# A change to a kernel

A Trainium2 kernel in raw Bass. Each change is traced through the code before it is run; then its result is given, and at the end why.

## The inputs

From the reference program:

~~~python
kernel_name = 'mk_lm_tower_d1_tok_ids1024_r4_4f51e9'
~~~

The reference program's inputs, by name, type and shape:

~~~text
x: int32 [8, 256]
L0_tok_level_emb: float32 [32, 256]
L0_attn_Wq: float32 [256, 256]
L0_attn_bq: float32 [256]
L0_attn_Wk: float32 [256, 256]
L0_attn_bk: float32 [256]
L0_attn_Wv: float32 [256, 256]
L0_attn_bv: float32 [256]
L0_attn_Wo: float32 [256, 256]
L0_attn_bo: float32 [256]
L0_attn_Er: float32 [512, 16]
L0_ffn_norm1_w: float32 [256]
L0_ffn_norm2_w: float32 [256]
L0_ffn_wq: float32 [256, 256]
L0_ffn_wk: float32 [256, 256]
L0_ffn_wv: float32 [256, 256]
L0_ffn_wo: float32 [256, 256]
L0_ffn_router_w: float32 [256, 8]
L0_ffn_sh_gate: float32 [256, 512]
L0_ffn_sh_up: float32 [256, 512]
L0_ffn_sh_down: float32 [512, 256]
L0_ffn_e_gate: float32 [8, 256, 512]
L0_ffn_e_up: float32 [8, 256, 512]
L0_ffn_e_down: float32 [8, 512, 256]
~~~

## The kernel

This version passes the check below. Parts that the changes do not touch are left out, as marked.

~~~python
import concourse.bass as bass
from concourse import mybir
from contextlib import ExitStack
F32 = mybir.dt.float32
F32R = mybir.dt.float32r
BF16 = mybir.dt.bfloat16
I32 = mybir.dt.int32
U32 = mybir.dt.uint32
ALU = mybir.AluOpType
ACT = mybir.ActivationFunctionType
AX = mybir.AxisListType
B, S, D = 8, 256, 256
T = B * S
H, DK = 16, 16
L = 32
E, F = 8, 512
P = 128
# ... lines 18 to 25 left out
SLOTS = len(LEFT)
KP = SLOTS * DK
L3 = 3 * L
HG = 4
NG = H // HG
BP = 4
NQUAD = B // BP
# ... lines 33 to 35 left out
COLS = NG * BP * QI * HG
PADV = 32
RB = 3
KR = KP + 1
# ... lines 40 to 50 left out
class Chain:
    def __init__(self, eng, sem):
        self.eng, self.sem, self.base, self.k, self.trip, self.per = eng, sem, 0, 0, None, 0
# ... lines 54 to 58 left out
    def __call__(self, ins, apart=None):
        ins.then_inc(self.sem, 1)
        self.k += 1
        done = self.base + self.k
        self.eng.wait_ge(self.sem, done if self.trip is None else self.trip * self.per + done)
        if apart is not None:
            self.eng.sem_inc(apart)
def build_program(nc, a, outs):
    ctx = ExitStack()
    with ctx:
        def sem(name):
            return ctx.enter_context(nc.semaphore(name))
        def kept(name, shape, dt):
            return ctx.enter_context(nc.sbuf_tensor(name, shape, dt))
        g = Shared()
        g.sem = sem
# ... lines 75 to 87 left out
        g.s_sw, g.s_zd = sem("shared_w"), sem("zeroed")
        g.s_ld = [sem("fa_load" + n) for n in names(LOADS)]
        g.s_w = sem("ex_w")
        def kept_right(name, shape):
            return ctx.enter_context(nc.sbuf_tensor(name, shape, F32, side="right"))
        with ExitStack() as mid:
            g.OT = mid.enter_context(nc.sbuf_tensor("OT", [P, NT, NG, P], F32))
            with ExitStack() as upper:
                g.QK = upper.enter_context(nc.sbuf_tensor("QK", [KR, RB, 2, H, S], BF16))
                with ExitStack() as low:
                    def lo(name, shape, dt):
                        return low.enter_context(nc.sbuf_tensor(name, shape, dt))
# ... lines 100 to 103 left out
                    g.OHX = lo("OHX", [P, B, S, HG], BF16)
                    g.OHT = lo("OHT", [P, 2, B, L], F32)
                    g.ErT = lo("ErT", [KP, 2 * S], BF16)
                    g.QT = lo("QT", [P, NG, KP], BF16)
# ... lines 108 to 118 left out
def split(eng, do, src, rest, rest2, out):
    do(eng.tensor_copy(out[0], src))
    do(eng.tensor_tensor(rest, src, out[0], ALU.subtract))
    do(eng.tensor_copy(out[1], rest))
    do(eng.tensor_tensor(rest2, rest, out[1], ALU.subtract))
    do(eng.tensor_copy(out[2], rest2))
def tables(nc, g, a):
    sem, ps = g.sem, g.ps
    s_in = [sem("in_" + n) for n in ("tok", "tab", "w", "er", "id", "wo", "bias", "dump", "const")]
    s_ohb, s_ohx = ([sem("tab_" + n + k) for k in names(2)] for n in ("codes", "onehot"))
    s_dve, s_pool = sem("tab_dve"), sem("tab_pool")
    s_lv, s_lvp, s_oh, s_sq, s_ln, s_keep, s_proj, s_sp, s_turn, s_qkTc, s_ac, s_made, s_idb, s_rs = (
        sem("tab_" + n) for n in "levels levelsB onehot3 square norm kept proj split turned qkTc ac made idb rstd".split())
    with ExitStack() as c:
        def sb(n, sh, dt):
            return c.enter_context(nc.sbuf_tensor("t_" + n, sh, dt))
        tok, tokf = sb("tok", [B, S], I32), sb("tokf", [B, S], F32)
        acc, Dl, nD, rD, zer = (sb(n, [B, S], F32) for n in ("acc", "Dl", "nD", "rD", "zer"))
        lev, selB = sb("lev", [B, S], BF16), sb("selB", [B, B, P], BF16)
        sel, lvl, code = sb("sel", [B, B, P], F32), sb("lvl", [L3, 1], F32), sb("code", [P, 2], F32)
        h4, lev4, iotaL = sb("h4", [B, HG], F32), sb("lev4", [B, S, HG], BF16), sb("iotaL", [P, L], F32)
        sq, one = sb("sq", [P, 2, 512], F32), sb("one", [P, 1], F32)
# ... lines 141 to 149 left out
        KT = sb("KT", [P, NG, KP], BF16)
        qkT = sb("qkT", [KP, 2, H, L], BF16)
# ... lines 152 to 159 left out
        TILES = 2 * B
        CUT = 6
        OWN = (range(0, CUT), range(CUT, TILES))
        levT = ps[:, 4].bitcast(BF16)[:, 512:512 + 2 * B]
        with nc.Block() as block:
# ... lines 165 to 179 left out
            def _(act):
# ... lines 181 to 199 left out
                copy(g.ErT[:], ps[0:KP, 4].bitcast(BF16)[:, 0:512]).then_inc(s_keep, 1)
                one_hot(4)
                act.wait_ge(s_turn, 2)
                for n in range(2):
                    copy(qkT[:, n].rearrange("p h l -> p (h l)"), ps[0:KP, 5 + n].bitcast(BF16)[:, 0:512]).then_inc(s_qkTc, 1)
# ... lines 205 to 209 left out
            def _(pool):
# ... lines 211 to 220 left out
                split(G, do, er[:], e1[:], e2[:], [x[:] for x in eparts])
# ... lines 222 to 230 left out
                split(G, do, rr[:], rr1[:], rr2[:], [rparts[:, n] for n in range(3)])
# ... lines 232 to 234 left out
            def _(dve):
# ... lines 236 to 263 left out
                V.scalar_tensor_tensor(lev4[:], lev[:].unsqueeze(2).to_broadcast([B, S, HG]), float(HG), h4[:].unsqueeze(1).to_broadcast([B, S, HG]),
# ... lines 265 to 269 left out
                split(V, do, tab[:], r1[:], r2[:], [x[:] for x in parts])
# ... lines 271 to 288 left out
                split(V, do, ac[:], a1[:], a2[:], [g.ACP[:, :, n * L:(n + 1) * L] for n in range(3)])
                dve.wait_ge(s_ac, 2)
                do(V.tensor_tensor(g.OHT[:].rearrange("p j b l -> p (j b) l"), iotaL[:].unsqueeze(1).to_broadcast([P, 2 * B, L]),
                                   levT.unsqueeze(2).to_broadcast([P, 2 * B, L]), ALU.is_equal))
# ... lines 293 to 295 left out
            def _(pe):
# ... lines 297 to 304 left out
                for n in range(2):
                    for k in range(HG):
# ... lines 307 to 320 left out
                def codes(k, x):
# ... lines 322 to 326 left out
                    mm(ps[:, 2 * k + x % 2], selB[:, c0 // (S * HG)], lev4[:].rearrange("b s h -> b (s h)")[:, c0 % (S * HG):c0 % (S * HG) + 512],
# ... lines 328 to 338 left out
                for n in range(4):
                    last = nc.tensor.transpose(ps[0:KP, 4].bitcast(BF16)[:, n * P:(n + 1) * P], EP[:, n].rearrange("p s d -> p (s d)"), g.identB[:])
# ... lines 341 to 343 left out
                for n, t in enumerate((g.QT, KT)):
                    for k in range(NG):
                        last = nc.tensor.transpose(ps[0:KP, 5 + n].bitcast(BF16)[:, k * P:(k + 1) * P], t[:, k], g.identB[:])
# ... lines 347 to 353 left out
                for h in range(H):
                    last = mm(ps[(h % HG) * L:(h % HG + 1) * L, 7, (h // HG) * L:(h // HG + 1) * L], qkT[:, 0, h], qkT[:, 1, h], start=True, stop=True,
# ... lines 356 to 358 left out
                for j in range(2):
                    last = nc.tensor.transpose(levT[:, j * B:(j + 1) * B], lev[:, j * P:(j + 1) * P], g.identB[0:B, 0:B])
# ... lines 361 to 364 left out
def level_attention(nc, g):
    sem, ps = g.sem, g.ps
    (s_evac, s_mx, s_tr, s_m, s_qp, s_qb, s_ap, s_ab, s_w, s_ws, s_pv, s_ot) = (
        sem("la_" + n) for n in "evac halfmax turned max q_made q_kept a_made a_kept sums sums_kept out out_kept".split())
    s_built, s_ready, s_exp = ([sem("la_" + n + k) for k in names(2)] for n in ("built", "ready", "exp"))
    s_end = [sem("la_end" + k) for k in names(2)]
    s_ones = sem("la_ones")
# ... lines 372 to 382 left out
    with ExitStack() as c:
        def sb(n, sh, dt):
            return c.enter_context(nc.sbuf_tensor("la_" + n, sh, dt))
        def flat(x, pattern):
            return x[:].rearrange(pattern)
        QB = flat(g.V2, "p t h d -> p (t h d)")[:, 0:2 * NG * BP * CH * HG // 2].bitcast(BF16)[0:KP].rearrange(
            "p (f g b i h) -> p f g b i h", f=2, g=NG, b=BP, i=CH)
        AQ = flat(g.XS, "p t d -> p (t d)")[:, 0:2 * NG * BP * CH * HG // 2].bitcast(BF16)[0:L3].rearrange(
            "p (f g b i h) -> p f g b i h", f=2, g=NG, b=BP, i=CH)
        WS = flat(g.HS, "p t d -> p (t d)").rearrange("p (r g h i) -> p r g h i", r=2, g=NG, h=HG)
# ... lines 393 to 397 left out
        with nc.Block() as block:
# ... lines 399 to 406 left out
            def _(pool):
                for r in range(RB):
                    nc.gpsimd.memset(g.QK[KP:KR, r, 1].rearrange("p h t -> p (h t)"), -1.0).then_inc(s_ones, 1)
                pool.wait_ge(s_ones, RB)
            @block.tensor
            def _(pe):
                mm = nc.tensor.matmul
                def make_unit(u):
                    ch, grp = divmod(u, NG)
# ... lines 416 to 425 left out
                    mm(ps[0:KP, banks[0]], g.QT[:, grp], rhs, start=True, stop=True).then_inc(s_qp, 1)
                    if need > 0:
                        pe.wait_ge(s_ab, need)
                    mm(ps[0:L3, banks[1]], g.ACP[:, grp], rhs, start=True, stop=True).then_inc(s_ap, 1)
                def build(n, jh):
# ... lines 431 to 435 left out
                    if n >= 2:
                        pe.wait_ge(s_exp[jh], n - 1)
# ... lines 438 to 459 left out
                def sum_levels(y, jh):
                    quad, st = 2 * y // NS, y % PAIRS
                    pe.wait_ge(s_exp[jh], 2 * y + 2)
# ... lines 463 to 470 left out
                def weigh(r, x, kept):
# ... lines 472 to 477 left out
                    for k in range(2):
                        for h in range(HG):
                            grp = 2 * gp + k
                            last = mm(OUT[h * PADV:(h + 1) * PADV, k * P:(k + 1) * P], g.VT[b * L:(b + 1) * L, grp * HG + h],
                                      WS[b * L:(b + 1) * L, r % 2, grp, h], start=True, stop=True, skip_group_check=True)
                    last.then_inc(s_pv, 1)
                def weigh_late(b):
                    if b == 0:
                        pe.wait_ge(s_ws, (LATE + 1) * PER)
                        pe.wait_ge(s_exp[0], N)
                        pe.wait_ge(s_exp[1], N)
                    for grp in range(NG):
                        for h in range(HG):
                            last = mm(ps[h * PADV:(h + 1) * PADV, b, grp * P:(grp + 1) * P], g.VT[b * L:(b + 1) * L, grp * HG + h],
                                      WS[b * L:(b + 1) * L, LATE % 2, grp, h], start=True, stop=True, skip_group_check=True)
# ... lines 493 to 517 left out
            def _(act):
                def keep_unit(u):
                    ch, grp = divmod(u, NG)
                    bank = BANKS[u % 2][1] if u < FIRST else BANKS[0][1]
                    act.wait_ge(s_ap, u + 1)
                    nc.scalar.activation(AQ[:, ch % 2, grp].rearrange("p b i h -> p (b i h)"), ps[0:L3, bank], ACT.Copy).then_inc(s_ab, 1)
# ... lines 524 to 526 left out
                def keep_out(r, x):
                    b, gp = divmod(x, 2)
                    t = ((r // 2) * BP + b) * 2 + r % 2
                    act.wait_ge(s_pv, r * PIECES + x + 1)
# ... lines 531 to 534 left out
                for n in range(N):
# ... lines 536 to 539 left out
                    for jh in range(2):
                        act.wait_ge(s_ready[jh], n + 1)
                        nc.scalar.activation(PT[:, n // 2 % 2, jh, n % 2], ps[:, 2 * (n % 2) + jh], ACT.Exp, scale=QK_SCALE).then_inc(s_exp[jh], 1)
# ... lines 543 to 549 left out
            def _(dve):
                def keep_unit(u):
                    ch, grp = divmod(u, NG)
                    bank = BANKS[u % 2][0] if u < FIRST else BANKS[0][0]
                    dve.wait_ge(s_qp, u + 1)
                    nc.vector.tensor_copy(QB[:, ch % 2, grp].rearrange("p b i h -> p (b i h)"), ps[0:KP, bank]).then_inc(s_qb, 1)
# ... lines 556 to 559 left out
                def keep_sums(ch):
                    r, part = divmod(ch, PER)
                    dve.wait_ge(s_w, ch + 1)
                    nc.vector.tensor_copy(WS[:, r % 2, :, :, part * CH:(part + 1) * CH],
                                          ps[:, 5].rearrange("p (g i h) -> p g h i", g=NG, h=HG)).then_inc(s_ws, 1)
# ... lines 565 to 584 left out
def pe_turn_rows(nc, pe, g, s, i):
    if not first(i):
        pe.wait_ge(s.at, i)
    for k in range(GT):
        for grp in range(NG):
            last = nc.tensor.transpose(g.ps[:, k, grp * P:(grp + 1) * P], g.OT[:, i * GT + k, grp], g.identF[:])
# ... lines 591 to 615 left out
def head_buffers(g, c, nc, tag):
    def sb(n, sh):
        return c.enter_context(nc.sbuf_tensor(tag + n, sh, F32))
    s = Shared()
    s.AT, s.ATT, s.rec = sb("AT", [P, GT, D]), sb("ATT", [P, DC, GC]), sb("rec", [P, GT * H])
    s.rows, s.recip, s.at, s.att, s.attc = (g.sem(tag + n) for n in ("rows", "recip", "at", "att", "attc"))
    return s
def project(nc, g, a):
    sem, ps = g.sem, g.ps
    (s_h, s_hs, s_var, s_rs, s_x, s_ms, s_r2, s_hn, s_ht, s_htc, s_moved, s_v, s_vk, s_dv, s_half, s_apart) = (
        sem("pj_" + n) for n in "h hs var rs x ms r2 hn ht htc moved v vkept dve half apart".split())
    s_q, s_hi, s_r1, s_mi, s_lo = ([sem("pj_" + n + k) for k in "qk"] for n in ("made_", "high_", "rest_", "mid_", "low_"))
    s_st = [sem("pj_stored" + n) for n in names(2)]
    with ExitStack() as c:
        def sb(n, sh, dt):
            return c.enter_context(nc.sbuf_tensor("pj_" + n, sh, dt))
# ... lines 632 to 639 left out
        with nc.Block() as block:
# ... lines 641 to 735 left out
            def _(act):
# ... lines 737 to 741 left out
                def turned(i):
# ... lines 743 to 759 left out
                act_keep_att(nc, act, g, s, 1, s_h)
                def trip(t, ahead):
                    residual(t + 1)
                    turned(t)
                    if ahead:
                        act_keep_att(nc, act, g, s, t + 2, s_h)
                    for n in range(2):
                        high(t, n)
                    mid(t, 0)
                    value(t)
                    mid(t, 1)
                for t in range(GN - 2):
                    trip(t, True)
                trip(GN - 2, False)
                turned(GN - 1)
                for n in range(2):
                    high(GN - 1, n)
                value(GN - 1)
                for n in range(2):
                    mid(GN - 1, n)
            @block.vector
            def _(dve):
                V = nc.vector
                do = Chain(dve, s_dv)
                def rest(i, n):
                    dve.wait_ge(s_hi[n], i + 1)
                    if i:
                        dve.wait_ge(s_lo[n], i)
                    V.tensor_tensor(r1[:, n], ps[:, 5 + n], parts[:, i % 2, n, 0], ALU.subtract).then_inc(s_r1[n], 1)
                def moments(i):
                    dve.wait_ge(s_hs, i + 1)
                    for k in range(GT):
                        do(V.bn_stats(st[:, k], g.HS[:, bass.ds(i * GT + k, 1)].rearrange("p o d -> p (o d)")), s_apart)
                        do(V.bn_aggr(mv[:, k, 0:2], st[:, k]))
                    V.tensor_scalar(mv[:, :, 2], mv[:, :, 1], LN_EPS, None, ALU.add).then_inc(s_var, 1)
                def layer_norm(i):
                    dve.wait_ge(s_rs, i + 1)
                    do(V.tensor_tensor(mv[:, :, 6], mv[:, :, 3], mv[:, :, 3], ALU.mult))
                    do(V.tensor_tensor(mv[:, :, 6], mv[:, :, 6], mv[:, :, 1], ALU.mult))
                    V.tensor_scalar(mv[:, :, 4], mv[:, :, 6], RMS_EPS, None, ALU.add).then_inc(s_ms, 1)
                    for k in range(GT):
                        V.tensor_scalar(g.XS[:, bass.ds(i * GT + k, 1), 0:D], g.HS[:, bass.ds(i * GT + k, 1)], mv[:, k, 0:1], mv[:, k, 3:4],
                                        ALU.subtract, ALU.mult).then_inc(s_x, 1)
                def rms_norm(i):
                    dve.wait_ge(s_x, i * GT + GT)
                    dve.wait_ge(s_r2, i + 1)
                    if not first(i):
                        dve.wait_ge(s_ht, i)
                    for k in range(GT):
                        V.scalar_tensor_tensor(hn[:, k:k + 1], g.XS[:, bass.ds(i * GT + k, 1), 0:D], mv[:, k, 5:6], w1[:].unsqueeze(1),
                                               ALU.mult, ALU.mult).then_inc(s_hn, 1)
                for n in range(2):
                    V.memset(r1[0:1, n, 0:1], 0.0).then_inc(s_r1[n], 1)
                    dve.wait_ge(s_r1[n], 1)
                for i in range(2):
                    dve_divide_heads(nc, dve, g, s, i)
                moments(0)
                layer_norm(0)
                dve.wait_ge(s_moved, 64)
                rms_norm(0)
                def trip(t, ahead):
                    if ahead:
                        dve_divide_heads(nc, dve, g, s, t + 2)
                    moments(t + 1)
                    layer_norm(t + 1)
                    rest(t, 0)
                    rms_norm(t + 1)
                    rest(t, 1)
                for t in range(GN - 3):
                    trip(t, True)
                trip(GN - 3, True)
                trip(GN - 2, False)
                for n in range(2):
                    rest(GN - 1, n)
def load_packed(g, sp, u, slots=range(SLOTS)):
    b, half = divmod(u, 2)
    hs = slice(half * UNIT, (half + 1) * UNIT)
    src = g.qd.rearrange("k a (h d) t -> k a d h t", d=DK)
    for k, side in enumerate((LEFT, RIGHT)):
        for n in slots:
# ... lines 840 to 847 stand in the diff
    PAIRS = B * HP
    UP = UNIT // 2
    UNITS = 2 * B
# ... lines 851 to 863 stand in the diff
            b, grp = divmod(y, NG)
            return g.OT[:, 2 * b:2 * b + 2, grp], ps[:, 6 + y % 2, 0:S].rearrange("p (f i) -> p f i", f=2)
        with nc.Block() as block:
            @block.sync
            def _(sp):
                for u in range(4, UNITS):
                    sp.wait_ge(s_ld[u % LOADS], u // LOADS * LOADED)
                    if u >= 2 * RB:
                        sp.wait_ge(s_lg, (u - 2 * RB + 1) * UP)
                    load_packed(g, sp, u)
                for e in range(E):
                    sp.dma_start(g.WG[:, e], a["e_gate"][e].rearrange("(c p) f -> p c f", p=P)).then_inc(g.s_w, 16)
            @block.tensor
            def _(pe):
                mm = nc.tensor.matmul
                def scores(x):
                    b, h = divmod(x, H)
                    if h % UNIT == 0:
                        u = x // UNIT
                        pe.wait_ge(s_ld[u % LOADS], (u // LOADS + 1) * LOADED)
                    if x >= 2:
                        pe.wait_ge(s_max, x - 1)
                    for half in range(2):
                        last = mm(ps[:, h % 2, half * S:(half + 1) * S], QK[0:KP, b % RB, 0, h, half * P:(half + 1) * P], QK[0:KP, b % RB, 1, h],
                                  start=True, stop=True)
                    last.then_inc(s_sc, 1)
                def less_max(x):
# ... lines 891 to 897 stand in the diff
                        h = 2 * hp + k
                        for jh in range(2):
                            last = mm(ps[:, 2 + 2 * (x % 2) + k, jh * S:(jh + 1) * S], QK[:, b % RB, 1, h, jh * P:(jh + 1) * P], QK[:, b % RB, 0, h],
                                      start=True, stop=True)
                    last.then_inc(s_lg, 1)
                def weigh(y, jhs):
                    b, grp = divmod(y, NG)
                    if jhs[0] == 0:
                        if grp == 0:
                            pe.wait_ge(s_vs, b + 1)
                        pe.wait_ge(s_exp, 2 * y + 2)
                        if y >= 2:
                            pe.wait_ge(s_ot[y % 2], y // 2)
                    for jh in jhs:
                        for k in range(HG):
                            last = mm(ps[32 * k:32 * k + PADV, 6 + y % 2, 0:S],
                                      Vs[:, b % 2, jh, HG * grp + k], PT[:, y % 2, k, jh], start=jh == 0, stop=jh == 1, skip_group_check=True)
                    if jhs[-1] == 1:
                        last.then_inc(s_pv, 1)
                for x in range(2 * LEAD):
                    scores(x)
                for x in range(PAIRS):
                    ahead = 2 * (x + LEAD)
                    if ahead < B * H:
                        scores(ahead)
                    less_max(x)
                    if ahead < B * H:
                        scores(ahead + 1)
                    if x >= 2:
                        weigh(x // 2 - 1, (x % 2,))
                weigh(GROUPS - 1, (0, 1))
            @block.gpsimd
            def _(pool):
                pool.wait_ge(s_pad, 1)
                do = Chain(pool, s_pad)
# ... lines 933 to 951 stand in the diff
                    nc.scalar.activation(to, src, ACT.Copy).then_inc(s_ot[0], 1)
                for q in range(3):
                    max_row(q)
                for x in range(PAIRS):
                    act.wait_ge(s_lg, x + 1)
                    y = x // 2
                    if x % 2 == 0 and y >= 2:
                        act.wait_ge(s_pv, y - 1)
                    nc.scalar.activation(PT[:, y % 2, 2 * (x % 2):2 * (x % 2) + 2], ps[:, 2 + 2 * (x % 2):4 + 2 * (x % 2)].rearrange("p k (j i) -> p k j i", j=2),
                                         ACT.Exp, scale=QK_SCALE).then_inc(s_exp, 1)
                    if x % 2 == 0 and x // 2 + 3 < GROUPS:
                        max_row(x // 2 + 3)
                    if x % 4 == 3:
                        keep_out((x - 3) // 2)
            @block.vector
            def _(dve):
                def keep_out(y):
                    dve.wait_ge(s_pv, y + 1)
                    to, src = out_of(y)
                    nc.vector.tensor_copy(to, src).then_inc(s_ot[1], 1)
                def turn(q):
# ... lines 973 to 979 stand in the diff
                for x in range(B * H):
                    b, h = divmod(x, H)
                    dve.wait_ge(s_sc, x + 1)
                    grp, k = divmod(h, HG)
                    nc.vector.reduce_max(m[:, b % 2, grp, 2 * k:2 * k + 2], ps[:, h % 2].rearrange("p (f j) -> p f j", f=2), AX.X).then_inc(s_max, 1)
                    if x % HG == 1 and x > HG:
                        turn(x // HG - 1)
                    y = x // HG - 6
                    if x % 8 == 4 and y > 0:
                        keep_out(y)
                turn(GROUPS - 1)
                for y in range(B * H // HG - 5, GROUPS, 2):
                    keep_out(y)
def route(nc, g, a):
    sem, ps = g.sem, g.ps
    (s_in, s_h, s_x2, s_var, s_r2, s_hn, s_ht, s_htc, s_h2, s_lg, s_lgk, s_dv, s_half, s_kept, s_apart) = (
        sem("rt_" + n) for n in "in h x2 var r2 hn ht htc h2 logits lkept dve half kept apart".split())
    with ExitStack() as c:
        def sb(n, sh, dt):
            return c.enter_context(nc.sbuf_tensor("rt_" + n, sh, dt))
        s = head_buffers(g, c, nc, "rt_")
        st, mv, half = sb("st", [P, GT, 6], F32), sb("mv", [P, GT, 6], F32), sb("half", [P, GT], F32)
        X2, hn, hT = sb("X2", [P, GT, D], F32), sb("hn", [P, GT, D], F32), sb("hT", [P, DC, GC], F32)
        w2, W, rw = sb("w2", [P, D], F32), sb("W", [P, DC, D], F32), sb("rw", [P, DC, E], F32)
        with nc.Block() as block:
            @block.sync
            def _(sp):
                for o, i in ((W, a["wo"]), (w2, a["w2"]), (rw, a["rw"])):
                    sp.dma_start(o[:], i).then_inc(s_in, 16)
                for o, i in ((g.SG, "sh_gate"), (g.SU, "sh_up"), (g.SD, "sh_down")):
                    sp.dma_start(o[:], a[i].rearrange("(c p) f -> p c f", p=P)).then_inc(g.s_sw, 16)
                for e in range(E):
                    for o, i in ((g.WU, "e_up"), (g.WD, "e_down")):
                        sp.dma_start(o[:, e], a[i][e].rearrange("(c p) f -> p c f", p=P)).then_inc(g.s_w, 16)
            @block.gpsimd
            def _(pool):
                nc.gpsimd.memset(half[:], -0.5).then_inc(s_half, 1)
                pool.wait_ge(s_half, 1)
                with pool.Fori(0, GN) as t:
                    pool.wait_ge(s_var, t + 1)
                    nc.gpsimd.tensor_tensor(mv[:, :, 4], mv[:, :, 3], half[:], ALU.pow).then_inc(s_r2, 1)
                    pool.wait_ge(s_hn, t * GT + GT)
                    nc.gpsimd.tensor_copy(g.XS[:, bass.ds(t * GT, GT), 0:D], hn[:]).then_inc(s_kept, 1)
            @block.tensor
            def _(pe):
                mm = nc.tensor.matmul
                def output(i):
                    pe.wait_ge(s.attc, i + 1)
                    if not first(i):
                        pe.wait_ge(s_x2, i)
                    for k in range(GT):
                        for cc in range(DC):
                            last = mm(ps[:, 3, k * D:(k + 1) * D], s.ATT[:, cc, k * P:(k + 1) * P], W[:, cc], start=cc == 0, stop=cc == DC - 1)
                    last.then_inc(s_h, 1)
                def turn_normed(i):
                    pe.wait_ge(s_hn, i * GT + GT)
                    for k in range(GT):
                        for cc in range(DC):
                            last = nc.tensor.transpose(ps[:, 4, cc * GC + k * P:cc * GC + (k + 1) * P], hn[:, k, cc * P:(cc + 1) * P], g.identF[:])
                    last.then_inc(s_ht, 1)
                def logits(i):
                    pe.wait_ge(s_htc, i + 1)
                    pe.wait_ge(s_lgk, i + 1)
                    for k in range(GT):
                        for cc in range(DC):
                            last = mm(ps[:, 5, k * E:(k + 1) * E], hT[:, cc, k * P:(k + 1) * P], rw[:, cc], start=cc == 0, stop=cc == DC - 1)
                    last.then_inc(s_lg, 1)
                for i in range(2):
                    pe_turn_rows(nc, pe, g, s, i)
                    if i == 1:
                        pe.wait_ge(s_in, 48)
                        output(0)
                    pe_turn_att(nc, pe, g, s, i)
                def trip(t, ahead):
                    if ahead:
                        pe_turn_rows(nc, pe, g, s, t + 2)
                    output(t + 1)
                    turn_normed(t)
                    if ahead:
                        pe_turn_att(nc, pe, g, s, t + 2)
# ... lines 1060 to 1066 left out
            def _(act):
                def turned(i):
# ... lines 1069 to 1075 left out
                with act.Fori(0, GN - 2) as t:
                    turned(t)
                    act_keep_att(nc, act, g, s, t + 2, s_h)
                for i in range(GN - 2, GN):
                    turned(i)
            @block.vector
            def _(dve):
# ... lines 1083 to 1104 left out
                def keep_logits(i):
                    dve.wait_ge(s_lg, i + 1)
# ... lines 1107 to 1127 left out
def experts(nc, g, a, outs):
    sem, ps = g.sem, g.ps
    (s_hid, s_sil, s_act_, s_y, s_acc, s_out, s_c, s_m, s_cnt, s_dv, s_pos) = (
        sem("ex_" + n) for n in "hidden silu act y acc out consts member count dve places".split())
    (s_xT, s_xTc, s_g, s_u, s_si, s_h, s_hT, s_hTc, s_yd, s_yk, s_pay, s_apart) = (
        sem("slot_" + n) for n in "xT xTc gate up silu hid hidT hidTc down ykept payload apart".split())
    s_d, s_e, s_dd, s_ee = (sem("top_" + n) for n in "diff exp diff2 exp2".split())
    s_x = [sem("slot_x" + n) for n in names(2)]
    s_sc = sem("ex_scattered")
    s_add = [sem("slot_added" + n) for n in names(2)]
    NS = SLOTS_X
    with ExitStack() as c:
        def sb(n, sh, dt):
            return c.enter_context(nc.sbuf_tensor("ex_" + n, sh, dt))
# ... lines 1142 to 1146 left out
        before, ones, place, tile_no = sb("before", [P, P], F32), sb("ones", [P, P], BF16), sb("place", [P, E, NT], F32), sb("tile_no", [P, NS, E], F32)
# ... lines 1148 to 1155 left out
        part, wt, row, to = sb("part", [P, 2, 2], F32), sb("wt", [P, 2], F32), sb("row", [P, 2], F32), sb("to", [P, 2], U32)
        ov = outs[0:T].rearrange("(t p) d -> p t d", p=P)
        with nc.Block() as block:
            @block.sync
            def _(sp):
                for o, i in ((before, "before"), (place, "place"), (tile_no, "tile_no"), (iota, "iota"), (ids, "ids")):
                    sp.dma_start(o[:], a[i]).then_inc(s_c, 16)
                sp.wait_ge(s_sc, NT * 2 * 16)
# ... lines 1164 to 1177 left out
            def _(pool):
                pool.wait_ge(s_pos, 1)
                for t in range(NT):
                    for n in range(2):
                        nc.gpsimd.indirect_dma_start(out=g.xs, out_offset=bass.IndirectOffsetOnAxis(ap=pidx[:, n, t:t + 1], axis=0),
                                                     in_=g.XS[:, t], in_offset=None).then_inc(s_sc, 16)
                def add_slot(s, n, before):
# ... lines 1185 to 1188 left out
                    nc.gpsimd.indirect_dma_start(out=outs, out_offset=bass.IndirectOffsetOnAxis(ap=to[:, n:n + 1], axis=0),
# ... lines 1190 to 1303 left out
            def _(dve):
# ... lines 1305 to 1392 left out
                def keep_y(s, n, added):
                    if not first(added):
                        dve.wait_ge(s_add[n], added)
                    do(V.tensor_copy(to[:, n:n + 1], row[:, n:n + 1]))
# ... lines 1397 to 1419 left out
def kernel(**inputs):
# ... lines 1421 to 1427 left out
    def stacked(w):
        return np.swapaxes(w.reshape(w.shape[:-1] + (NG, HG, DK)), -3, -2).reshape(w.shape[:-1] + (HG, NG * DK))
    sel = np.zeros((B, B, P), np.float32)
    sel[np.arange(B), np.arange(B)] = 1
    arrays = dict(
        before=np.triu(np.ones((P, P), np.float32), 1),
# ... lines 1434 to 1437 left out
        h4=np.ascontiguousarray(np.broadcast_to(np.arange(HG, dtype=np.float32), (B, HG))),
        code=np.stack([HG * (np.arange(P) % L) + np.arange(P) // L, -(HG * (np.arange(P) % L) + np.arange(P) // L)], 1).astype(np.float32),
# ... lines 1440 to 1444 left out
        bias=np.ascontiguousarray(np.broadcast_to(np.stack([stacked(given("L0_attn_b" + k)) for k in "qk"], 1)[:, None], (HG, L, 2, NG * DK))
# ... lines 1446 to 1459 left out
    return r.results[0]["out"][:T].reshape(B, S, D)
~~~

## The check

Each version is built for the chip and then run in the instruction-level simulator with its race detector on. The run must end, and the outputs must be finite and agree with the reference within bounds. A version can fail by a data race, a semaphore race, a deadlock, NaN or inf, wrong values, a read of memory that it has not written, or a refusal by the build. The simulator fills memory that was never written with NaN and refuses most reads of bytes that still belong to an earlier tile.

## Change 1, to the kernel above

~~~diff
--- before.py
+++ after.py
@@ -840,8 +840,8 @@
             sp.dma_start(g.QK[n * DK:(n + 1) * DK, b % RB, k, hs], src[k, side[n], :, hs, b * S:(b + 1) * S]).then_inc(g.s_ld[u % LOADS], 16)
 def full_attention(nc, g, a):
     sem, ps = g.sem, g.ps
-    (s_sc, s_max, s_mt, s_lg, s_exp, s_pv, s_vs, s_pad) = (
-        sem("fa_" + n) for n in "scores max turned less exp pv values pad".split())
+    (s_sc, s_max, s_mt, s_mv, s_lg, s_exp, s_pv, s_vs, s_pad) = (
+        sem("fa_" + n) for n in "scores max turned moved less exp pv values pad".split())
     s_row, s_ot = ([sem("fa_" + n + k) for k in names(2)] for n in ("row", "out"))
     s_ld, QK = g.s_ld, g.QK
     HP = H // 2
@@ -851,13 +851,13 @@
     GROUPS = B * NG
     LEAD = HP
     BLK = 32
-    ROWED = P // BLK * 16
+    BLKS = P // BLK
     LOADED = 2 * SLOTS * 16
     with ExitStack() as c:
         def sb(n, sh, dt):
             return c.enter_context(nc.sbuf_tensor("fa_" + n, sh, dt))
         m = sb("m", [P, 2, NG, BLK], BF16)
-        MT = sb("MT", [P, 2, BLK], BF16)
+        MT, MR = sb("MT", [P, 2, BLK], BF16), sb("MR", [2 * HG, 2, P], BF16)
         PT = sb("PT", [P, 2, HG, 2, S], F32)
         Vs = sb("Vs", [P, 2, 2, H, PADV], F32)
         def out_of(y):
@@ -891,7 +891,7 @@
                     b, hp = divmod(x, HP)
                     if x % 2 == 0:
                         q = x // 2
-                        pe.wait_ge(s_row[q % 2], (q // 2 + 1) * ROWED)
+                        pe.wait_ge(s_row[q % 2], (q // 2 + 1) * 16)
                     if x >= 2:
                         pe.wait_ge(s_exp, x - 1)
                     for k in range(2):
@@ -933,19 +933,29 @@
                 do.base = 1
                 do(nc.gpsimd.memset(Vs[:, :, :, :, DK:PADV], 0.0))
                 do(nc.gpsimd.memset(Vs[:, :, :, :, DK:DK + 1], 1.0))
-                for b in range(B):
+                def move(q):
+                    pool.wait_ge(s_mt, q + 1)
+                    if q >= 2:
+                        pool.wait_ge(s_row[q % 2], q // 2 * 16)
+                    for x in range(BLKS):
+                        nc.gpsimd.tensor_copy(MR[:, q % 2, x * BLK:(x + 1) * BLK], MT[x * BLK:x * BLK + 2 * HG, q % 2]).then_inc(s_mv, 1)
+                        pool.wait_ge(s_mv, q * BLKS + x + 1)
+                def values(b):
                     if b >= 2:
                         pool.wait_ge(s_pv, (b - 1) * NG)
                     nc.gpsimd.tensor_copy(Vs[:, b % 2, :, :, 0:DK], g.V2[:, 2 * b:2 * b + 2]).then_inc(s_vs, 1)
                     pool.wait_ge(s_vs, b + 1)
+                for q in range(GROUPS):
+                    move(q)
+                    if q % NG == 1:
+                        values(q // NG)
             @block.scalar
             def _(act):
                 def max_row(q):
                     b, grp = divmod(q, NG)
-                    act.wait_ge(s_mt, q + 1)
-                    to = QK[KP:KR, b % RB, 0, grp * HG:(grp + 1) * HG].rearrange("p h (f x i) -> p (h f) x i", f=2, x=P // BLK)
-                    for x in range(P // BLK):
-                        act.dma_start(to[:, :, x], MT[x * BLK:x * BLK + 2 * HG, q % 2]).then_inc(s_row[q % 2], 16)
+                    act.wait_ge(s_mv, (q + 1) * BLKS)
+                    act.dma_start(QK[KP:KR, b % RB, 0, grp * HG:(grp + 1) * HG].rearrange("p h (f i) -> p (h f) i", f=2), MR[:, q % 2]
+                                  ).then_inc(s_row[q % 2], 16)
                 def keep_out(y):
                     act.wait_ge(s_pv, y + 1)
                     to, src = out_of(y)
@@ -973,7 +983,7 @@
                     b, grp = divmod(q, NG)
                     dve.wait_ge(s_max, (q + 1) * HG)
                     if q >= 2:
-                        dve.wait_ge(s_row[q % 2], q // 2 * ROWED)
+                        dve.wait_ge(s_mv, (q - 1) * BLKS)
                     nc.vector.transpose(MT[:, q % 2], m[:, b % 2, grp]).then_inc(s_mt, 1)
                 nc.vector.memset(m[:], 0.0).then_inc(s_pad, 1)
                 dve.wait_ge(s_pad, 1)
~~~

### Trace

1. Hunks in order.
 - Names: adds `s_mv` ("moved"), nine names for nine strings.
 - Constants: `ROWED` (64) becomes `BLKS = P // BLK` = 4. A new tile `MR` is [8, 2, 128] bf16, 512 bytes per partition.
 - PE `less_max`: waits `s_row[q % 2]` for 16 per use instead of 64.
 - Pool: `move(q)` does four copies MT -> MR, with `values(b)` placed after the moves with q % 4 == 1.
 - ACT `max_row`: one DMA from MR into the QK row instead of four from MT, gated by `s_mv`.
 - DVE `turn`: the MT reuse wait moves from `s_row` to `s_mv`.

2. Does MR carry the same data in the same order? `reduce_max` writes column 2k+f of m for head k, half f. The transpose works on 32×32 blocks, so MT[32x + 2k+f, i] holds row 32x+i. The copy takes partitions 32x..32x+7, columns 0..31, to MR[0:8, q%2, 32x:32x+32]. So MR[2k+f, 32x+i] is the max for head k, half f, row 32x+i.
 The DMA target is QK[KP:KR, slot, 0, 4 heads] as "p (h f) i", shape [1, 8, 128]. h steps 256 elements and f steps 128, so (h f) merges evenly. Source [8, 128] walks 2k+f, then i. The element at h=k, f, i is the wanted one. Partition KP is a single row and no later dim steps partitions. The source takes its partitions from dim 0. The mapping holds.

3. Is all of MR[:, q%2] written before the DMA reads it? x = 0..3 covers columns 0..127 on all 8 partitions. Each copy increments `s_mv`, and pool waits `q * BLKS + x + 1`: q=0 gives 1..4, q=5 gives 21..24, q=31 gives 125..128. ACT waits `(q + 1) * BLKS`: 4, 24, 128. The count is met only by the last copy of q. Closed.

4. Are the copies legal on the Pool engine? Source and destination are both SBUF, bf16, with starts 0/32/64/96 -> 0 and 8 partitions. PSUM is not touched. The one-quadrant rule for two SBUF inputs concerns VectorE ops; these copies have one input. The Trainium skill describes core k as serving its own 16 partitions and does not say what a `tensor_copy` with shifted start does. That leaves a small doubt. On the skill's warning that consecutive Pool instructions are no barrier between cores: no Pool instruction reads MR, and each copy is followed by a wait on its completion. `values` reads V2, written in an earlier phase. No stale Pool-to-Pool read arises.

5. MR reuse. `move(q)` for q >= 2 waits `q // 2 * 16` on `s_row[q % 2]`. q=2 waits 16 on row 0, which is DMA 0. q=31 waits 240 on row 1, the 15th DMA of that parity, q=29. Can two DMAs of one parity be in flight and mix their increments? DMA q needs `move(q)`, which needs DMA q-2 at its full count. So only one is open per semaphore, as the skill's DMA page asks. PE's `(q // 2 + 1) * 16` is then exact: q=0 16, q=17 144, q=31 256. Closed.

6. MT reuse. `turn(q)` waits `(q - 1) * BLKS`. q=2 waits 4, which is move 0 complete; q=31 waits 120, which is move 29. Only pool reads MT now. The dropped DMA wait goes with the dropped DMA read. Does m lose protection? Batch b+2 overwrites m[b%2] from DVE x=16b+32. `turn(4b+5)` at x=16b+25 waited for move 4b+3, which waited `s_mt` of turn 4b+3. So the transpose that read m is complete. Closed.

7. QK row reuse. `max_row(q)` is issued after exp of x=2(q-3), so after `s_lg` at 2(q-3)+1. The slot's earlier reader is group q-12, with pairs up to 2(q-12)+1, earlier still. q=12: readers are x=0,1, and the issue comes after x=18. Closed.

8. Can pool's new in-line order lock up? `values(b)` for b >= 2 waits `s_pv` at (b-1)*4, which is weigh(4b-5), issued by PE at x=8b-7. Take b=2: weigh(3) at PE x=9.
 - PE first issues scores(35), which needs `s_max` 34, so DVE x=33. The turns before that reduce go up to x=29, turn(6), needing move 4.
 - less_max(9) needs row 4.
 - exp through x=7 has max_row(6) before it on ACT, issued after x=6, needing move 6.
 - values(2) follows move 9.
 All needed moves (at most 6) come before it. Middle b=5: weigh(15), row 16, turn(18) needing move 16, ACT max_row(18), all before move 21. Last b=7: weigh(23), max_row(26), all before move 29. No cycle here.

9. Does a later move wait in a circle? `move(q)` needs max_row(q-2), issued after exp 2(q-5), whose less_max needs row q-5. `turn(q)` at DVE x=4q+5 needs move q-2, hence max_row(q-4), hence PE at x=2q-14. That PE point needs `s_max` near 4q-12, below 4q+5. Middle q=16: PE at 18 needs `s_max` of about 52, while turn is at DVE 69. Start: ACT issues rows 0, 1, 2; move 2 needs row 0 complete and turn 2 at DVE x=13, inside the 16 scores issued ahead. values(0) and values(1) have no `s_pv` wait. Closed.

10. Do values arrive late? weigh(4b) waits `s_vs` b+1 at PE x=8b+2, after less_max(8b+2), which needs row 4b+1 and so move 4b+1, immediately before values(b). DVE reaches turn(4b+1) at x=16b+9 past keep_out(4b-5), whose weigh is at PE x=8b-7. For b=1: weigh(4) at x=10, move 5, values(1). values(b) in turn waits only weigh(4b-5). Vs reuse is still guarded by `s_pv`. ACT keep_out(4b-4) at x=8b-5 waits weigh(4b-4), issued by PE at that same x. No cycle.

11. Space: growth is 512 bytes per partition. The total needs allocation lines that are left out, so no sum is formed.

12. Weighing. No fault found. The riskiest access is pool's write of MR while an earlier row DMA may still read it. `pool.wait_ge(s_row[q % 2], q // 2 * 16)` closes it at full DMA counts. The riskiest order is `values` inside the move loop, which has several groups of slack. Residual doubt is the shifted-partition Pool copy and the unseen space total. The forecast is a pass.

Verdict before the run: it passes the check (chance of passing: 87 in 100).

### Result

The version passed the check. It also gave the right result on a Trainium2 chip.

## Why change 1 passed

A near version failed with a data race:

~~~text
RaceCondition: Serialization hazard (Pool instruction with Q7 core 0 reading SBUF partitions 32-47 then Pool instruction with Q7 core 2 reading SBUF partitions 32-47): the earlier instruction is Pool instruction #86 and engine Pool is only synchronized with Pool instructions through #80 when the current instruction issues; two Q7 cores both reading, or both writing, the same 16 SBUF partitions at the same time can corrupt data and hang the Pool engine (seen on trn2 hardware). Make the Pool engine wait for the earlier instruction's completion before it issues the current one.
Earlier instruction:
[cut]
~~~

From that version to this one:

~~~diff
--- before.py
+++ after.py
@@ -940,11 +940,14 @@
                     for x in range(BLKS):
                         nc.gpsimd.tensor_copy(MR[:, q % 2, x * BLK:(x + 1) * BLK], MT[x * BLK:x * BLK + 2 * HG, q % 2]).then_inc(s_mv, 1)
-                for b in range(B):
+                        pool.wait_ge(s_mv, q * BLKS + x + 1)
+                def values(b):
                     if b >= 2:
                         pool.wait_ge(s_pv, (b - 1) * NG)
                     nc.gpsimd.tensor_copy(Vs[:, b % 2, :, :, 0:DK], g.V2[:, 2 * b:2 * b + 2]).then_inc(s_vs, 1)
                     pool.wait_ge(s_vs, b + 1)
-                    for grp in range(NG):
-                        move(b * NG + grp)
+                for q in range(GROUPS):
+                    move(q)
+                    if q % NG == 1:
+                        values(q // NG)
             @block.scalar
             def _(act):
~~~

The place that could break is Pool. The change puts copies with shifted sources, `MT[x * BLK:x * BLK + 2 * HG, q % 2]`, beside `values(b)`, which reads `g.V2` from start partition 0.

Q7 cores are counted from the operand's start. The copy at x = 1 therefore reads partitions 32-39 on core 0, while `values` reads partitions 32-47 on core 2. The rule, from the message, is that two cores must not both read the same 16 partitions at the same time. Pool must wait for the earlier instruction's completion.

`pool.wait_ge(s_mv, q * BLKS + x + 1)` after each copy does this. On the other side, `pool.wait_ge(s_vs, b + 1)` ends `values` before the next move.

The near version lacked the first wait. Its message names core 0, then core 2, reading 32-47. That is likely an x = 1 copy followed by `values`, since no other Pool instruction in `full_attention` reads that range from start 0. There, `pool.wait_ge(s_row[q % 2], q // 2 * 16)` in `move(q)` proved completion only through move q-2, so the latest copies were still open.

The near diff also reorders `values`, but only the added wait bears on this message.

The trace in hindsight. The forecast was right. Step 4 came closest to deciding it: "each copy is followed by a wait on its completion". It used that wait only to rule out stale reads, and did not see two cores reading the same partitions. Step 12 then ranked the MR write first, where the near run points to the neighbouring Pool copies.

The recounts hold: 125..128 in step 3, 240 and 256 in step 5, 120 in step 6, PE x=9 and DVE x=33 in step 8.

The pass settles the doubts about the shifted-partition copy (step 4) and the space total (step 11, resting on left-out lines). The chip run also gave the right result with that copy.

To carry over. When Pool copies with a shifted start partition are placed beside a Pool copy starting at partition 0, map each operand's partitions to Q7 cores from its own start. Where two cores meet on the same 16 partitions, even only to read, look for a completion wait between the two instructions.
